# A change to a kernel

A Trainium2 kernel in raw Bass. Each change is traced through the code before it is run; then its result is given, and at the end why.

## The inputs

From the reference program:

~~~python
kernel_name = 'mk_sandwich_d2_jaxref_r8_7dfe58'
~~~

The reference program's inputs, by name, type and shape:

~~~text
L0_attn_hidden_states: float32 [1, 1024, 512]
L0_attn_Wq: float32 [512, 512]
L0_attn_Wk: float32 [128, 512]
L0_attn_Wv: float32 [128, 512]
L0_attn_Wo: float32 [512, 512]
L0_ffn_gate_w: int32 [512, 1792]
L0_ffn_gate_z: int32 [4, 1792]
L0_ffn_gate_s: float32 [4, 1792]
L0_ffn_up_w: int32 [512, 1792]
L0_ffn_up_z: int32 [4, 1792]
L0_ffn_up_s: float32 [4, 1792]
L0_ffn_down_w: int32 [1792, 512]
L0_ffn_down_z: int32 [14, 512]
L0_ffn_down_s: float32 [14, 512]
L1_attn_in_proj_w: float32 [18560, 512]
L1_attn_conv_w: float32 [10240, 1, 4]
L1_attn_conv_b: float32 [10240]
L1_attn_dt_bias: float32 [128]
L1_attn_A_log: float32 [128]
L1_attn_D: float32 [128]
L1_attn_norm_w: float32 [8192]
L1_attn_out_proj_w: float32 [512, 8192]
L1_ffn_W_gate: float32 [1376, 512]
L1_ffn_W_up: float32 [1376, 512]
L1_ffn_W_down: float32 [512, 1376]
~~~

## The kernel

This version passes the check below. Parts that the changes do not touch are left out, as marked.

~~~python
from contextlib import ExitStack
import numpy as np
import concourse.bass as bass
from concourse import mybir
F32 = mybir.dt.float32
I32 = mybir.dt.int32
ALU = mybir.AluOpType
ACT = mybir.ActivationFunctionType
AX = mybir.AxisListType
BF16 = mybir.dt.bfloat16
P = 128
S = 1024
D = 512
NT = S // P
KD = D // P
HALF = 512
NH, NKV, HD = 32, 8, 16
REP = NH // NKV
TOPK = 128
ROUNDS = TOPK // 8
# ... lines 21 to 29 stand in the diff
FORCE = 0
KEYS = [(TILE_ORDER[u // REP] + 1) * P for u in range(UNITS)]
SC_AT = [sum(KEYS[:u]) for u in range(UNITS)]
EPS = 1e-5
LOW = -1.0e30
MH, MP, MN, MG = 128, 64, 128, 8
INTER = MH * MP
GC = INTER // MG
GH = MH // MG
CT = GC // P
TAPS = 4
NORMS = 4
def build_program(nc, a, out):
    ctx = ExitStack()
    def sem(name):
        return ctx.enter_context(nc.semaphore(name))
    def psum(name, shape):
        return ctx.enter_context(nc.psum_tensor(name, shape, F32))
    def allocator(stack):
        def sb(name, shape, dt=F32):
            return stack.enter_context(nc.sbuf_tensor(name, shape, dt))
        return sb
    sb = allocator(ctx)
    pA, pB, pC, pD = (psum(n, [P, 2 * HALF]) for n in ("pA", "pB", "pC", "pD"))
    x_res = sb("x_res", [P, NT, D])
    xT = sb("xT", [P, KD, S])
    y_acc = sb("y_acc", [P, NT, D])
    ident = sb("ident", [P, P])
    tri_le = sb("tri_le", [P, P])
    tri_gt = sb("tri_gt", [P, P])
    ones = sb("ones", [P, P])
    stats = sb("stats", [P, NT, 6])
    mean_var = sb("mean_var", [P, NT, 2])
    var_eps = sb("var_eps", [P, NT])
    std = sb("std", [P, NT])
    rstd = sb("rstd", [P, NT])
    with ExitStack() as st:
        s_ = allocator(st)
        cosT = s_("cosT", [P, S])
        sinT = s_("sinT", [P, S])
        w_qk = s_("w_qk", [P, 4, KD, P])
        w_o = s_("w_o", [P, KD, D])
        qT = s_("qT", [P, S])
        kT = s_("kT", [P, S])
        v_all = s_("v_all", [P, NT, NKV, HD + 1])
# ... lines 75 to 83 stand in the diff
        future_h = s_("future_h", [P, P], BF16)
        tabs = s_("tabs", [P, 5, SELECTING])
        st6 = s_("st6", [P, SELECTING, 6])
        mean, sd, slope, neg_thr, thr, tmp = (s_(n, [P, SELECTING])
                                              for n in ("mean", "sd", "slope", "neg_thr", "thr", "tmp"))
        cur, lo, hi, gap = (s_(n, [P, SELECTING, 2]) for n in ("cur", "lo", "hi", "gap"))
        m_up, m_down = (s_(n, [P, SELECTING], I32) for n in ("m_up", "m_down"))
        cand = s_("cand", [P, SELECTING, 9])
        hot, hot2 = (s_(n, [P, SELECTING, 8]) for n in ("hot", "hot2"))
        iota8 = s_("iota8", [P, 8])
        good_n = s_("good_n", [1, 16], I32)
        good_min = s_("good_min", [1, 1], I32)
        top8 = s_("top8", [P, 8])
        row_max = s_("row_max", [P, UNITS])
        neg_max = s_("neg_max", [P, UNITS])
        inv_sum = s_("inv_sum", [P, REP])
    with ExitStack() as st:
        s_ = allocator(st)
        q_gu_i = s_("q_gu_i", [P, 2, 2, KD, P], I32)
        q_gu_z = s_("q_gu_z", [P, 2, 2, KD, P], I32)
        q_gu_s = s_("q_gu_s", [P, 2, 2, KD, P])
        q_d_i = s_("q_d_i", [P, 2, D], I32)
        q_d_z = s_("q_d_z", [P, 2, D], I32)
# ... lines 107 to 109 left out
        ff_gate = s_("ff_gate", [P, S])
        ff_h = s_("ff_h", [P, 2, S])
    with ExitStack() as st:
        s_ = allocator(st)
# ... lines 114 to 128 left out
        conv_in = s_("conv_in", [P, 2, TAPS - 1 + S])
        conv_out = s_("conv_out", [P, 2, S])
        bT = s_("bT", [P, S])
        cT = s_("cT", [P, S])
# ... lines 133 to 163 left out
    exp_ready = sem("exp_ready")
    probs_ready = sem("probs_ready")
    probs_turned = sem("probs_turned")
# ... lines 167 to 175 left out
    def dve_linker(dve):
        count = [0]
        def link(ins):
            count[0] += 1
            ins.then_inc(dve_step, 1)
            dve.wait_ge(dve_step, count[0])
# ... lines 182 to 209 left out
    def pe_turn_x(pe, n):
        for t in range(NT):
# ... lines 212 to 215 left out
            for k in range(KD):
                last = nc.tensor.transpose(dst[:, k * P:(k + 1) * P], y_acc[:, t, k * P:(k + 1) * P], ident[:, :])
# ... lines 218 to 225 left out
    def credit(eng, s, n):
        eng.sem_inc(s, n)
# ... lines 228 to 233 left out
    var_ln = [sem("var_known_a"), sem("var_known_b")]
    sd_ready = [sem("sd_ready_a"), sem("sd_ready_b")]
    sd_step = sem("sd_step")
    thr_ready = [sem("thr_ready_a"), sem("thr_ready_b")]
    act_counted = sem("act_counted")
    dve_counted = sem("dve_counted")
    pick_step = sem("pick_step")
    below_masked = sem("below_masked")
    below_ready = sem("below_ready")
    best_taken = sem("best_taken")
    good_summed = sem("good_summed")
    good_total = sem("good_total")
    good_read = sem("good_read")
    strike_step = sem("strike_step")
    chosen = sem("chosen")
    keep_ready = sem("keep_ready")
    def unit(u):
        return TILE_ORDER[u // REP], u % REP
    def keys(u):
        return (unit(u)[0] + 1) * P
    def scores_of(u):
        return sc[:, SC_AT[u]:SC_AT[u] + keys(u)]
# ... lines 256 to 262 stand in the diff
        sp.dma_start(x_res[:, :, :], a["x"]).then_inc(x_loaded, 16)
        for dst, src in ((ident, "ident"), (tri_le, "tri_le"), (tri_gt, "tri_gt"), (ones, "ones"),
                         (cosT, "cosT"), (sinT, "sinT")):
            sp.dma_start(dst[:, :], a[src]).then_inc(const_loaded, 16)
        sp.dma_start(tabs[:, :, :], a["tabs"]).then_inc(const_loaded, 16)
        sp.dma_start(w_v[:, :, :], a["w_v"]).then_inc(const_loaded, 16)
        sp.dma_start(w_o[:, :, :], a["w_o"]).then_inc(const_loaded, 16)
        with sp.Fori(0, NKV) as g:
            sp.wait_ge(qk_used, g + 1)
            sp.dma_start(w_qk[:, :], a["w_qk"][bass.ds(g, 1)].rearrange("a p m k c -> (a p) m k c"))\
                .then_inc(wqk_loaded, 16)
    def attn_pe(pe):
        pe.wait_ge(const_loaded, CONSTS)
        pe_turn_x(pe, 0)
        pe.wait_ge(xT_ready, NT)
        for t in range(NT):
            if t >= 2:
                pe.wait_ge(v_copied, t - 1)
            dst = pB[:, (t % 2) * HALF:(t % 2) * HALF + P]
            for k in range(KD):
                last = nc.tensor.matmul(dst, xT[:, k, t * P:(t + 1) * P], w_v[:, k, :],
                                        start=(k == 0), stop=(k == KD - 1))
            last.then_inc(v_ready, 1)
        pe.wait_ge(v_copied, NT)
        with pe.Fori(0, NKV) as g:
            pe.wait_ge(wqk_loaded, 16 * (g + 1))
            pe.wait_ge(good_read, 2 * g + 1)
            for m in range(4):
                ps = (pA, pB)[m % 2]
                if m < 2:
                    pe.wait_ge(scores_used, g * UNITS + 2)
# ... lines 294 to 302 left out
            pe.wait_ge(masks_ready, 2)
            for u in range(UNITS):
                t, h = unit(u)
                if u < 2:
                    pe.wait_ge(rope_used, 4 * g + 3 + u)
                else:
                    pe.wait_ge(scores_used, g * UNITS + u + 1)
                ps = (pA, pB)[u % 2]
                n = keys(u)
                for c in range(0, n, HALF):
                    e = min(n, c + HALF)
                    nc.tensor.matmul(ps[:, c:e], qT[HD * 2 * h:HD * 2 * (h + 1), t * P:(t + 1) * P],
                                     kT[HD * 2 * h:HD * 2 * (h + 1), c:e], start=True, stop=(e < n))
                nc.tensor.matmul(ps[:, n - P:n], ident_h[:, :], future_h[:, :], start=False, stop=True)\
                    .then_inc(scores_ready, 1)
            def flag(b):
                pe.wait_ge(good_summed, 2 * g + b + 1)
                pe.wait_ge(good_read, 2 * g + b + 1)
                lo_, hi_, _ = BATCHES[b]
                nc.tensor.matmul(pA[0:1, 0:hi_ - lo_], ones[:, 0:1], tmp[:, lo_ - REP:hi_ - REP],
                                 start=True, stop=True).then_inc(good_total, 1)
            def turn(u):
# ... lines 325 to 334 stand in the diff
                nk = keys(u) // P
                pe.wait_ge(probsT_ready, g * UNITS + u + 2)
                if h == 0:
                    pe.wait_ge(heads_used, g * NT + j + 1)
                at = (j % 2) * HALF + h * (HD + 1)
                for k in range(nk):
                    last = nc.tensor.matmul(pD[:, at:at + HD + 1], pT[:, u % 2, k, :],
# ... lines 342 to 348 stand in the diff
                turn(u)
                if u >= 1:
                    weigh(u - 1)
            weigh(UNITS - 1)
        pe.wait_ge(heads_used, NKV * NT + 2)
        for t in range(NT):
            if t >= 2:
                pe.wait_ge(ao_ready, t - 1)
            dst = pA[:, (t % 2) * HALF:(t % 2 + 1) * HALF]
            for k in range(KD):
                last = nc.tensor.transpose(dst[:, k * P:(k + 1) * P], y_acc[:, t, k * P:(k + 1) * P], ident[:, :])
            last.then_inc(ao_turned, 1)
        for t in range(NT):
            pe.wait_ge(ao_ready, t + 1)
            if t >= 2:
                pe.wait_ge(wo_copied, t - 1)
            dst = pB[:, (t % 2) * HALF:(t % 2 + 1) * HALF]
            for k in range(KD):
                last = nc.tensor.matmul(dst, xT[:, k, t * P:(t + 1) * P], w_o[:, k, :],
                                        start=(k == 0), stop=(k == KD - 1))
            last.then_inc(wo_done, 1)
    def attn_act(act):
# ... lines 371 to 377 left out
        credit(act, exp_ready, UNITS)
        credit(act, act_counted, 2)
        credit(act, probsT_ready, 1)
        with act.Fori(0, NKV) as g:
            def deviation(b):
                lo, hi, _ = BATCHES[b]
                s = slice(lo - REP, hi - REP)
                act.wait_ge(var_ln[b], g + 1)
                nc.scalar.activation(sd[:, s], sd[:, s], ACT.Ln).then_inc(sd_step, 1)
                act.wait_ge(sd_step, 2 * g + b + 1)
                nc.scalar.activation(sd[:, s], sd[:, s], ACT.Exp, scale=0.5).then_inc(sd_ready[b], 1)
            def count(b, i):
                lo, _, mid = BATCHES[b]
                act.wait_ge(thr_ready[b], g * SEARCH + i + 1)
                done = g * SEARCH * sum(N_ACT) + counts_before(N_ACT, b, i)
                for u in range(lo, mid):
                    act.wait_ge(act_counted, done + u - lo + 1)
                    nc.scalar.activation(junk[:, (u - lo + counts_before(N_ACT, b, i)) % 2, 0:keys(u)], scores_of(u),
                                         ACT.Sign, bias=neg_thr[:, u - REP:u - REP + 1],
                                         accum_out=cur[:, u - REP, 1:2]).then_inc(act_counted, 1)
            def exponentials(u):
                if u < REP:
# ... lines 400 to 408 stand in the diff
                if u >= 2:
                    act.wait_ge(heads_ready, g * UNITS + u - 1)
                n = keys(u)
# ... lines 412 to 428 stand in the diff
            nc.scalar.activation(xT[:, :, t * P:(t + 1) * P], src, ACT.Copy).then_inc(ao_ready, 1)
        for t in range(NT):
            act.wait_ge(wo_done, t + 1)
            nc.scalar.activation(y_acc[:, t, :], pB[:, (t % 2) * HALF:(t % 2 + 1) * HALF], ACT.Copy).then_inc(wo_copied, 1)
        act_std(act, 1)
        act_std(act, 2)
    def attn_pool(pool):
        with pool.Fori(0, NKV) as g:
            def lower(u):
# ... lines 438 to 457 stand in the diff
        dve_norm_into(dve, link, 0, 0)
        dve.wait_ge(v_copied, NT)
        dve.wait_ge(const_loaded, CONSTS)
        nc.vector.tensor_copy(ident_h[:, :], ident[:, :]).then_inc(masks_ready, 1)
        link(nc.vector.tensor_tensor(zb[:, 0, 0:P], tri_le[:, :], ident[:, :], ALU.subtract))
        nc.vector.tensor_scalar(future_h[:, :], zb[:, 0, 0:P], LOW, None, ALU.mult).then_inc(masks_ready, 1)
        for k in range(8):
# ... lines 465 to 475 stand in the diff
            def step(ins):
                steps[0] += 1
                ins.then_inc(pick_step, 1)
                dve.wait_ge(pick_step, g * PICK_STEPS + steps[0])
            nc.vector.tensor_copy(v_grp[:, :, :], v_all[:, :, bass.ds(g, 1), :].rearrange("p t a d -> p (t a) d"))
            for m, dst in ((0, qT), (1, kT)):
                dve.wait_ge(rope_q, 4 * g + 2 * m + 1)
                nc.vector.tensor_tensor(zb[:, 0, :], pA[:, :], cosT[:, :], ALU.mult).then_inc(rope_used, 1)
                dve.wait_ge(rope_q, 4 * g + 2 * m + 2)
                nc.vector.tensor_tensor(zb[:, 1, :], pB[:, :], sinT[:, :], ALU.mult).then_inc(rope_used, 1)
                dve.wait_ge(rope_used, 4 * g + 2 * m + 2)
                nc.vector.tensor_tensor(dst[:, :], zb[:, 0, :], zb[:, 1, :], ALU.add).then_inc(qkT_ready, 1)
                dve.wait_ge(qkT_ready, 2 * g + m + 1)
            dve.sem_inc(qk_used, 1)
            def take(u):
                dve.wait_ge(scores_ready, g * UNITS + u + 1)
                dve.wait_ge(exp_ready, g * UNITS + u + 1)
                nc.vector.tensor_scalar(scores_of(u), (pA, pB)[u % 2][:, 0:keys(u)], 1.0, None, ALU.mult, ALU.max,
                                        accum_out=row_max[:, u:u + 1]).then_inc(scores_used, 1)
            def sample(u):
                dve.wait_ge(scores_used, g * UNITS + u + 3)
                return nc.vector.bn_stats(st6[:, u - REP, :], scores_of(u)[:, 0:min(SAMPLE, keys(u) - P)])
            def variance(b):
                lo, hi, _ = BATCHES[b]
                s = slice(lo - REP, hi - REP)
                nc.vector.tensor_tensor(mean[:, s], st6[:, s, 1], st6[:, s, 4], ALU.add)
                step(nc.vector.tensor_tensor(sd[:, s], st6[:, s, 2], st6[:, s, 5], ALU.add))
                nc.vector.tensor_scalar(mean[:, s], mean[:, s], 0.5, None, ALU.mult)
                nc.vector.scalar_tensor_tensor(out=sd[:, s], in0=sd[:, s], scalar=1e-20, in1=inv_n[:, s],
                                               op0=ALU.max, op1=ALU.mult).then_inc(var_ln[b], 1)
            def first_thresholds(b):
                lo_, hi_, _ = BATCHES[b]
                s = slice(lo_ - REP, hi_ - REP)
                dve.wait_ge(sd_ready[b], g + 1)
                nc.vector.tensor_tensor(slope[:, s], it[:, s], sd[:, s], ALU.mult)
                step(nc.vector.tensor_tensor(tmp[:, s], zt[:, s], sd[:, s], ALU.mult))
                step(nc.vector.tensor_tensor(cur[:, s, 0], tmp[:, s], mean[:, s], ALU.add))
                nc.vector.tensor_scalar(neg_thr[:, s], cur[:, s, 0], -1.0, None, ALU.mult).then_inc(thr_ready[b], 1)
                nc.vector.scalar_tensor_tensor(out=lo[:, s, 0], in0=sd[:, s], scalar=-6.0, in1=mean[:, s],
                                               op0=ALU.mult, op1=ALU.add)
                nc.vector.scalar_tensor_tensor(out=hi[:, s, 0], in0=sd[:, s], scalar=6.0, in1=mean[:, s],
                                               op0=ALU.mult, op1=ALU.add)
                nc.vector.tensor_copy(lo[:, s, 1], n_seen[:, s])
                step(nc.vector.memset(hi[:, s, 1], 0.0))
            def count(b, i):
                _, hi_, mid = BATCHES[b]
                before = counts_before(N_DVE, b, i)
# ... lines 523 to 529 stand in the diff
                lo_, hi_, mid = BATCHES[b]
                s, s_act = slice(lo_ - REP, hi_ - REP), slice(lo_ - REP, mid - REP)
# ... lines 532 to 538 stand in the diff
                step(nc.vector.tensor_scalar(m_down[:, s], cur[:, s, 1], AIM, None, ALU.is_lt))
                apart(dve)
                nc.vector.copy_predicated(lo[:, s, :], wide(m_up), cur[:, s, :])
                step(nc.vector.copy_predicated(hi[:, s, :], wide(m_down), cur[:, s, :]))
                if i == 0:
                    step(nc.vector.scalar_tensor_tensor(out=tmp[:, s], in0=cur[:, s, 1], scalar=AIM, in1=slope[:, s],
                                                        op0=ALU.subtract, op1=ALU.mult))
                    step(nc.vector.tensor_tensor(cur[:, s, 0], cur[:, s, 0], tmp[:, s], ALU.add))
                elif i < SEARCH - 1:
                    step(nc.vector.tensor_tensor(gap[:, s, :], hi[:, s, :], lo[:, s, :], ALU.subtract))
                    step(nc.vector.reciprocal(tmp[:, s], gap[:, s, 1]))
                    step(nc.vector.scalar_tensor_tensor(out=tmp[:, s], in0=lo[:, s, 1], scalar=AIM, in1=tmp[:, s],
                                                        op0=ALU.subtract, op1=ALU.mult))
                    step(nc.vector.tensor_tensor(tmp[:, s], tmp[:, s], gap[:, s, 0], ALU.mult))
                    step(nc.vector.tensor_tensor(cur[:, s, 0], lo[:, s, 0], tmp[:, s], ALU.subtract))
                else:
                    nc.vector.tensor_copy(cur[:, s, :], hi[:, s, :])
                    step(nc.vector.tensor_scalar(m_up[:, s], lo[:, s, 1], TOPK + 0.25, None, ALU.is_lt))
                    apart(dve)
                    step(nc.vector.copy_predicated(cur[:, s, :], wide(m_up), lo[:, s, :]))
                    step(nc.vector.tensor_copy(cand[:, s, 0], cur[:, s, 0]))
                if i < SEARCH - 1:
                    nc.vector.tensor_scalar(neg_thr[:, s], cur[:, s, 0], -1.0, None, ALU.mult)\
                        .then_inc(thr_ready[b], 1)
            def mask_below(u):
                dve.wait_ge(best_taken, g * SELECTING + u - REP + 1)
                nc.vector.tensor_scalar(zb[:, (u - REP) % 3, 0:keys(u)], scores_of(u), cur[:, u - REP, 0:1], LOW,
                                        ALU.is_ge, ALU.mult).then_inc(below_masked, 1)
            def best_below(u):
                dve.wait_ge(below_ready, g * SELECTING + u - REP + 1)
                apart(dve)
                nc.vector.max(cand[:, u - REP, 1:9], zb[:, (u - REP) % 3, 0:keys(u)]).then_inc(best_taken, 1)
            def strike_out(u):
                s_u, w_u, m_u = scores_of(u), zb[:, 0, 0:keys(u)], zb[:, 1, 0:keys(u)]
# ... lines 573 to 585 left out
                nc.vector.memset(thr[:, u - REP:u - REP + 1], LOW / 8)
# ... lines 587 to 590 left out
            def choose(b):
                lo_, hi_, _ = BATCHES[b]
                n = hi_ - lo_
                s = slice(lo_ - REP, hi_ - REP)
                dve.wait_ge(best_taken, g * SELECTING + hi_ - REP + 3)
                wide = lambda x: x[:, s].rearrange("p (u a) -> p u a", a=1).to_broadcast([P, n, 8])
                eight = iota8[:, :].rearrange("p (a k) -> p a k", a=1).to_broadcast([P, n, 8])
                step(nc.vector.tensor_scalar(tmp[:, s], cur[:, s, 1], -1.0, float(TOPK), ALU.mult, ALU.add))
                step(nc.vector.tensor_tensor(hot[:, s, :], eight, wide(tmp), ALU.is_equal))
                nc.vector.tensor_tensor(hot2[:, s, :], hot[:, s, :], cand[:, s, 1:9], ALU.mult)
                step(nc.vector.tensor_tensor(hot[:, s, :], hot[:, s, :], cand[:, s, 0:8], ALU.mult))
                nc.vector.tensor_reduce(tmp[:, s], hot2[:, s, :], AX.X, ALU.add)
                step(nc.vector.tensor_reduce(thr[:, s], hot[:, s, :], AX.X, ALU.add))
                nc.vector.tensor_tensor(tmp[:, s], tmp[:, s], thr[:, s], ALU.is_lt).then_inc(good_summed, 1)
                dve.wait_ge(good_total, 2 * g + b + 1)
                nc.vector.tensor_copy(good_n[0:1, 0:n], pA[0:1, 0:n]).then_inc(good_read, 1)
                dve.wait_ge(good_read, 2 * g + b + 2)
                step(nc.vector.tensor_reduce(good_min[0:1, 0:1], good_n[0:1, 0:n], AX.X, ALU.min))
                apart(dve)
                least = nc.vector.value_load(good_min[0:1, 0:1], min_val=0, max_val=P)
                with dve.If(least < P + FORCE):
                    for u in range(lo_, hi_):
                        found = nc.vector.value_load(good_n[0:1, u - lo_:u - lo_ + 1], min_val=0, max_val=P)
                        with dve.If(found < P + FORCE):
                            strike_out(u)
# ... lines 616 to 625 stand in the diff
                at = (j % 2) * HALF
                o = pD[:, at:at + REP * (HD + 1)].rearrange("p (h d) -> p h d", h=REP)
                nc.vector.reciprocal(inv_sum[:, :], o[:, :, HD]).then_inc(inv_ready, 1)
                dve.wait_ge(inv_ready, g * NT + j + 1)
                dst = y_acc[:, t, bass.ds(g * (REP * HD), REP * HD)].rearrange("p (h d) -> p h d", h=REP)
                nc.vector.tensor_tensor(dst, o[:, :, 0:HD],
                                        inv_sum[:, :].rearrange("p (h a) -> p h a", a=1).to_broadcast([P, REP, HD]),
                                        ALU.mult).then_inc(heads_used, 1)
# ... lines 634 to 665 stand in the diff
            for i in range(a1 - a0):
                u = b0 + i
                if u < b1:
# ... lines 669 to 681 stand in the diff
            assert steps[0] == PICK_STEPS, steps[0]
        dve.wait_ge(wo_copied, NT)
        dve_residual(dve, link, 1)
    def ffn_plan(name, nf, quant, w_gu_src, w_d_src, norm):
        names = ("gu_raw_used", "d_raw_used", "gu_ready", "d_ready", "gu_used",
                 "d_used", "gate_ready", "silu_ready", "up_ready", "h_ready", "down_ready", "added", "dq_step")
        sems = {s: sem(f"{name}_{s}") for s in names}
        for s in ("gu_loaded", "d_loaded"):
            sems[s] = [sem(f"{name}_{s}_{p}") for p in ("even", "odd")]
        return dict(sems, nf=nf, quant=quant, gu=w_gu_src, d=w_d_src, norm=norm, pairs=(nf - 1) // 2)
    def ffn_steps(eng, f, step, first, tail):
        first()
        with eng.Fori(0, f["pairs"]) as j:
            for p in range(2):
                step(2 * j + 1 + p, (1 + p) % 2, j + p)
        for it in range(2 * f["pairs"] + 1, f["nf"]):
            tail(it, it % 2, it // 2)
    def ffn_loads(sp, f):
        gu_free = f["gu_raw_used"] if f["quant"] else f["gu_used"]
        d_free = f["d_raw_used"] if f["quant"] else f["d_used"]
        def load(it, par, nth):
            sp.wait_ge(gu_free, it + 1)
# ... lines 704 to 723 left out
    def ffn_pe(pe, f):
# ... lines 725 to 739 left out
        def down(it, par, nth):
# ... lines 741 to 745 left out
            for t in range(NT):
                pe.wait_ge(f["added"], it * NT + t + 1)
                ps = (pC, pD)[t // 2 % 2][:, (t % 2) * HALF:(t % 2 + 1) * HALF]
                nc.tensor.matmul(ps, ff_h[:, par, t * P:(t + 1) * P], w_d[:, par, :], start=True, stop=True)\
                    .then_inc(f["down_ready"], 1)
        def step(it, par, nth):
            gate_up(it, par, nth)
            down(it - 1, 1 - par, nth - 1 + par)
        ffn_steps(pe, f, step, lambda: gate_up(0, 0, 0), step)
        down(f["nf"] - 1, (f["nf"] - 1) % 2, (f["nf"] - 1) // 2)
    def ffn_act(act, f):
        act_copy_xT(act, f["norm"])
        credit(act, f["silu_ready"], 1)
# ... lines 759 to 763 left out
    def ffn_dve(dve, f, link):
        dve.wait_ge(xn_turned, (f["norm"] + 1) * NT)
        link(nc.vector.memset(y_acc[:, :, :], 0.0))
        credit(dve, f["h_ready"], 1)
        credit(dve, f["added"], 4)
        credit(dve, f["gu_used"], 2)
        credit(dve, f["d_used"], 2)
        if f["quant"]:
            credit(dve, f["gu_raw_used"], 2)
            credit(dve, f["d_raw_used"], 2)
# ... lines 774 to 800 left out
        def add_down(it, par):
            for t in range(NT):
                dve.wait_ge(f["down_ready"], it * NT + t + 1)
                ps = (pC, pD)[t // 2 % 2][:, (t % 2) * HALF:(t % 2 + 1) * HALF]
# ... lines 805 to 812 left out
        def step(it, par, nth):
            hidden(it, par)
            unpack_gu(it + 1, 1 - par, nth + par)
            add_down(it - 1, 1 - par)
            unpack_d(it + 1, 1 - par, nth + par)
# ... lines 818 to 820 left out
        ffn_steps(dve, f, step if f["quant"] else tail, first, tail)
# ... lines 822 to 864 left out
    def mamba_pe(pe):
# ... lines 866 to 874 left out
        for ps, tri in ((pB, tri_le), (pC, tri_gt), (pD, ones)):
# ... lines 876 to 880 left out
        credit(pe, m["quad_done"], 2)
        credit(pe, m["decay_raw"], 2)
        with pe.Fori(0, MG) as g:
# ... lines 884 to 892 left out
            def turn_hs(c):
                ps = (pB, pC)[c % 2]
                pe.wait_ge(m["silu_ready"], g * NC + c + 2)
                pe.wait_ge(m["hs_copied"], g * CT + c + 1)
                for z in range(NT):
                    last = nc.tensor.transpose(ps[:, z * P:(z + 1) * P], conv_out[:, c % 2, z * P:(z + 1) * P], ident[:, :])
# ... lines 899 to 913 left out
            def turn_g(z):
# ... lines 915 to 919 left out
                for c in range(CT):
                    last = nc.tensor.transpose(pC[:, c * P:(c + 1) * P], y_tok[:, c * P:(c + 1) * P], ident[:, :])
# ... lines 922 to 931 left out
            for z in range(NT):
# ... lines 933 to 944 left out
                nc.tensor.transpose(pD[:, P:2 * P], bT[:, tok], ident[:, :]).then_inc(m["cb_raw"], 1)
# ... lines 946 to 968 left out
                if z:
                    turn_g(z - 1)
                    pe.wait_ge(m["gT_ready"], g * NT + z + 1)
                    for half in range(2):
                        last = nc.tensor.matmul(pC[:, half * HALF:(half + 1) * HALF], cT[:, tok],
# ... lines 974 to 976 left out
                if z < NT - 1:
# ... lines 978 to 981 left out
                    for half in range(2):
                        last = nc.tensor.matmul(pC[:, half * HALF:(half + 1) * HALF], b_tok[:, :],
# ... lines 984 to 987 left out
    def mamba_act(act):
# ... lines 989 to 993 left out
        nc.scalar.activation(x_dt[:, :], x_dt[:, :], ACT.Exp, scale=-1.0).then_inc(m["dt_act"], 1)
        nc.scalar.activation(a_neg[:, :], a_neg[:, :], ACT.Exp).then_inc(m["dt_act"], 1)
# ... lines 996 to 998 left out
        for dst, ps in ((e_start, pB), (e_end, pC), (e_chunk, pD)):
            nc.scalar.activation(dst[:, :, :].rearrange("p t h -> p (t h)"), ps[:, :], ACT.Exp)\
                .then_inc(m["decays_ready"], 1)
        credit(act, m["hbc_used"], 2)
        credit(act, m["gate_w_used"], 1)
        credit(act, m["proj_copied"], 2)
        credit(act, m["silu_ready"], 1)
        credit(act, m["hs_copied"], 2)
        credit(act, m["gate_silu"], 1)
        credit(act, m["gT_ready"], 1)
        credit(act, m["decay_ready"], 2)
        with act.Fori(0, MG) as g:
# ... lines 1011 to 1017 left out
            def copy_hs(c):
                act.wait_ge(m["turned"], g * CT + c + 1)
                nc.scalar.activation(hs[:, :, c * P:(c + 1) * P], (pB, pC)[c % 2][:, :].rearrange("p (z c) -> p z c", c=P),
# ... lines 1021 to 1034 left out
            def group_norm(z):
# ... lines 1036 to 1042 left out
                nc.scalar.activation(grp_rstd[:, :], ln_v[:, :], ACT.Exp, scale=-0.5).then_inc(m["rstd_ready"], 1)
            def copy_gT(z):
# ... lines 1045 to 1047 left out
                nc.scalar.activation(gT[:, :, :].rearrange("p c t -> p (c t)"), pC[:, :], ACT.Copy)\
                    .then_inc(m["gT_ready"], 1)
            for z in range(NT):
# ... lines 1051 to 1062 left out
                for j in range(NQ):
# ... lines 1064 to 1067 left out
                    nc.scalar.activation(decay[:, j % 2].rearrange("p h l -> p (h l)"), ps, ACT.Exp)\
# ... lines 1069 to 1073 left out
    def mamba_pool(pool):
        pool.wait_ge(m["dtA_ready"], 1)
        pool.wait_ge(m["dt_step"], 5)
        credit(pool, m["skip_ready"], 1)
# ... lines 1078 to 1108 left out
    def mamba_dve(dve, link):
# ... lines 1110 to 1131 left out
        credit(dve, m["conv_w_used"], 1)
        credit(dve, m["bc_used"], 1)
        credit(dve, m["out_w_used"], 1)
        credit(dve, m["conv_ready"], 2)
        credit(dve, m["g_ready"], 1)
        credit(dve, m["y_read"], 1)
        credit(dve, m["out_added"], 1)
        with dve.Fori(0, MG) as g:
            dve.wait_ge(m["conv_w_loaded"], 16 * (g + 1))
            for c in range(NC):
# ... lines 1142 to 1148 left out
                nc.vector.tensor_scalar(o, conv_in[:, c % 2, TAPS - 1:TAPS - 1 + S], w_conv[:, c, TAPS - 1:TAPS],
                                        w_conv[:, c, TAPS:TAPS + 1], ALU.mult, ALU.add).then_inc(m["conv_step"], 1)
                for k in range(TAPS - 2, -1, -1):
                    dve.wait_ge(m["conv_step"], own + TAPS - 1 - k)
                    ins = nc.vector.scalar_tensor_tensor(out=o, in0=conv_in[:, c % 2, k:k + S],
# ... lines 1154 to 1162 left out
            def variance(z):
                dve.wait_ge(m["sq_ready"], g * NT + z + 1)
                nc.vector.tensor_scalar(ssq[:, :], ssq[:, :], 1.0 / GC, EPS, ALU.mult, ALU.add).then_inc(m["v_ready"], 1)
# ... lines 1166 to 1173 left out
            for z in range(NT):
                dve.wait_ge(m["cb_raw"], g * NT + z + 1)
                nc.vector.tensor_tensor(cb[:, :], pD[:, 0:P], tri_le[:, :], ALU.mult).then_inc(m["cb_ready"], 1)
                if z:
                    variance(z - 1)
# ... lines 1179 to 1186 left out
                if z:
# ... lines 1188 to 1190 left out
                    nc.vector.tensor_tensor(by_head(y_off[:, :]), by_head(pC[:, :]), bcast(heads(e_start, z, g), MP),
# ... lines 1192 to 1204 left out
                if z < NT - 1:
                    if z:
# ... lines 1207 to 1210 left out
                        nc.vector.tensor_tensor(state[:, :], pC[:, :], state[:, :], ALU.add).then_inc(m["state_ready"], 1)
                    else:
                        dve.wait_ge(m["state_raw"], g * (NT - 1) + z + 1)
                        nc.vector.tensor_copy(state[:, :], pC[:, :]).then_inc(m["state_ready"], 1)
                else:
                    dve.sem_inc(m["y_step"], 1)
            variance(NT - 1)
# ... lines 1218 to 1221 left out
    def _(sp):
# ... lines 1223 to 1232 left out
    def _(pe):
# ... lines 1234 to 1238 left out
    def _(act):
# ... lines 1240 to 1249 left out
    def _(pool):
# ... lines 1251 to 1253 left out
    def _(dve):
# ... lines 1255 to 1267 left out
def rope_constants():
    inv = (1.0 / np.float32(10000.0) ** (np.arange(0, HD, 2, dtype=np.float32) / HD)).astype(np.float32)
    freqs = np.outer(np.arange(S, dtype=np.float32), inv).astype(np.float32)
    emb = np.concatenate([freqs, freqs], axis=-1)
    sign = np.where(np.arange(HD) < HD // 2, -1.0, 1.0).astype(np.float32)
    cos, sin = np.zeros((2, P, S), np.float32)
# ... lines 1274 to 1277 left out
def search_tables():
# ... lines 1279 to 1281 left out
    tabs = np.zeros((P, 5, SELECTING), np.float32)
    for i in range(SELECTING):
# ... lines 1284 to 1289 left out
def lay_out(x, wq, wk, wv, wo, gate_w, gate_z, gate_s, up_w, up_z, up_s, down_w, down_z, down_s,
# ... lines 1291 to 1294 left out
    arrays = {
        "x": x.reshape(NT, P, D).transpose(1, 0, 2),
        "ident": np.eye(P, dtype=np.float32), "ones": np.ones((P, P), np.float32),
# ... lines 1298 to 1350 left out
def kernel(**inputs):
# ... lines 1352 to 1357 left out
    out = nc.dram_tensor("out_dram", (S, D), F32, kind="ExternalOutput").ap()
    build_program(nc, aps, out.rearrange("(t p) d -> p t d", p=P))
    r = _run(nc, [{n + "_dram": w for n, w in arrays.items()}], core_ids=[0])
    return r.results[0]["out_dram"].reshape(1, S, D)
~~~

## The check

Each version is built for the chip and then run in the instruction-level simulator with its race detector on. The run must end, and the outputs must be finite and agree with the reference within bounds. A version can fail by a data race, a semaphore race, a deadlock, NaN or inf, wrong values, a read of memory that it has not written, or a refusal by the build. The simulator fills memory that was never written with NaN and refuses most reads of bytes that still belong to an earlier tile.

## Change 1, to the kernel above

~~~diff
--- before.py
+++ after.py
@@ -21,9 +21,15 @@
 UNITS = NT * REP
 SELECTING = UNITS - REP
 TILE_ORDER = [0, 7, 5, 2, 1, 6, 4, 3]
-BATCHES = ((4, 20, 15), (20, 32, 29))
+BATCHES = ((4, 20, 12), (20, 32, 27))
 FLAG_B_AT = 17
 SEARCH = 5
+EARLY = 3
+PER_ROUND = 4
+COUNT_ORDER = [(0, i) for i in range(EARLY)] + [(b, i + (EARLY if b == 0 else 0)) for i in range(SEARCH)
+                                                for b in (1, 0) if b or i + EARLY < SEARCH]
+LATE_EVERY = 5
+EXPS = 3
 AIM = 124.5
 SAMPLE = 256
 PICK_STEPS = 90
@@ -75,9 +81,9 @@
         v_grp = s_("v_grp", [P, NT, HD + 1])
         sc = s_("sc", [P, sum(KEYS)])
         zb = s_("zb", [P, 3, S])
-        kb = s_("kb", [P, 2, S])
+        dve_junk = s_("dve_junk", [P, 2, S], BF16)
         junk = s_("junk", [P, 2, S], BF16)
-        ex = s_("ex", [P, 2, S])
+        ex = s_("ex", [P, EXPS, S])
         w_v = ex[:, 0, 0:KD * P].rearrange("p (k c) -> p k c", k=KD)
         pT = s_("pT", [P, 2, NT, P])
         ident_h = s_("ident_h", [P, P], BF16)
@@ -256,7 +262,7 @@
     N_ACT = [mid - lo for lo, _, mid in BATCHES]
     N_DVE = [hi - mid for _, hi, mid in BATCHES]
     def counts_before(n, b, i):
-        return i * sum(n) + (n[0] if b else 0)
+        return sum(n[b_] for b_, _ in COUNT_ORDER[:COUNT_ORDER.index((b, i))])
     def batch_of(u):
         return 0 if u < BATCHES[1][0] else 1
     def attn_loads(sp):
@@ -325,10 +331,10 @@
                 if u < REP:
                     pe.wait_ge(exp_ready, g * UNITS + UNITS + u + 1)
                 else:
-                    pe.wait_ge(probs_ready, g * SELECTING + u - REP + 3)
+                    pe.wait_ge(probs_ready, g * SELECTING + u - REP + 1)
                 pe.wait_ge(probsT_ready, g * UNITS + u + 1)
                 for k in range(keys(u) // P):
-                    last = nc.tensor.transpose(pC[:, k * P:(k + 1) * P], ex[:, u % 2, k * P:(k + 1) * P], ident[:, :])
+                    last = nc.tensor.transpose(pC[:, k * P:(k + 1) * P], ex[:, u % EXPS, k * P:(k + 1) * P], ident[:, :])
                 last.then_inc(probs_turned, 1)
             def weigh(u):
                 j, h = divmod(u, REP)
@@ -342,7 +348,7 @@
                                             v_grp[:, k, :], start=(k == 0), stop=(k == nk - 1))
                 last.then_inc(heads_ready, 1)
             for u in range(UNITS):
-                if u == BATCHES[0][0]:
+                if u == EXPS - 1:
                     flag(0)
                 if u == FLAG_B_AT:
                     flag(1)
@@ -400,9 +406,9 @@
                     act.wait_ge(neg_max_ready, g + 1)
                 elif u == BATCHES[0][0] or u == BATCHES[1][0]:
                     act.wait_ge(chosen, 2 * g + batch_of(u) + 1)
-                if u >= 2:
-                    act.wait_ge(probs_turned, g * UNITS + u - 1)
-                nc.scalar.activation(ex[:, u % 2, 0:keys(u)], scores_of(u), ACT.Exp, bias=neg_max[:, u:u + 1],
+                if u >= EXPS:
+                    act.wait_ge(probs_turned, g * UNITS + u - EXPS + 1)
+                nc.scalar.activation(ex[:, u % EXPS, 0:keys(u)], scores_of(u), ACT.Exp, bias=neg_max[:, u:u + 1],
                                      scale=1.0 / float(np.sqrt(HD))).then_inc(exp_ready, 1)
             def copy_probs(u):
                 act.wait_ge(probs_turned, g * UNITS + u + 1)
@@ -412,17 +418,16 @@
                 nc.scalar.activation(pT[:, u % 2, 0:n // P, :], pC[:, 0:n].rearrange("p (n c) -> p n c", c=P),
                                      ACT.Copy).then_inc(probsT_ready, 1)
             deviation(0)
-            count(0, 0)
-            deviation(1)
-            count(1, 0)
-            for i in range(1, SEARCH):
-                count(0, i)
-                count(1, i)
+            for b, i in COUNT_ORDER:
+                if (b, i) == (1, 0):
+                    deviation(1)
+                count(b, i)
+            for u in range(EXPS - 1):
+                exponentials(u)
             for u in range(UNITS):
-                exponentials(u)
-                if u >= 1:
-                    copy_probs(u - 1)
-            copy_probs(UNITS - 1)
+                if u + EXPS - 1 < UNITS:
+                    exponentials(u + EXPS - 1)
+                copy_probs(u)
         for t in range(NT):
             act.wait_ge(ao_turned, t + 1)
             src = pA[:, (t % 2) * HALF:(t % 2 + 1) * HALF].rearrange("p (k c) -> p k c", k=KD)
@@ -438,20 +443,8 @@
                 z = zb[:, (u - REP) % 3, 0:keys(u)]
                 pool.wait_ge(below_masked, g * SELECTING + u - REP + 1)
                 nc.gpsimd.tensor_tensor(z, scores_of(u), z, ALU.add).then_inc(below_ready, 1)
-            def drop(u):
-                e = ex[:, u % 2, 0:keys(u)]
-                pool.wait_ge(keep_ready, g * SELECTING + u - REP + 1)
-                pool.wait_ge(exp_ready, g * UNITS + UNITS + u + 1)
-                nc.gpsimd.tensor_tensor(e, e, kb[:, u % 2, 0:keys(u)], ALU.mult).then_inc(probs_ready, 1)
-            (a0, a1, _), (b0, b1, _) = BATCHES
-            for u in range(a0, a1):
+            for u in range(REP, UNITS):
                 lower(u)
-            for i in range(a1 - a0):
-                if b0 + i < b1:
-                    lower(b0 + i)
-                drop(a0 + i)
-            for u in range(b0, b1):
-                drop(u)
     def attn_dve(dve, link):
         link(nc.vector.memset(v_all[:, :, :, HD:HD + 1], 1.0))
         dve.wait_ge(x_loaded, 16)
@@ -465,11 +458,10 @@
             link(nc.vector.memset(iota8[:, k:k + 1], float(k)))
         credit(dve, heads_used, 2)
         credit(dve, best_taken, 3)
-        credit(dve, dve_counted, 3)
+        credit(dve, dve_counted, 2)
         credit(dve, qk_used, 1)
         credit(dve, scores_used, 2)
         credit(dve, good_read, 1)
-        credit(dve, probs_ready, 2)
         zt, it, inv_n, half_n, n_seen = (tabs[:, i, :] for i in range(5))
         with dve.Fori(0, NKV) as g:
             steps = [0]
@@ -523,7 +515,7 @@
                 done = g * SEARCH * sum(N_DVE) + before
                 for u in range(mid, hi_):
                     dve.wait_ge(dve_counted, done + u - mid + 1)
-                    nc.vector.tensor_scalar(zb[:, (before + u - mid) % 3, 0:keys(u)], scores_of(u),
+                    nc.vector.tensor_scalar(dve_junk[:, (before + u - mid) % 2, 0:keys(u)], scores_of(u),
                                             cur[:, u - REP, 0:1], None, ALU.is_ge, ALU.add,
                                             accum_out=cur[:, u - REP, 1:2]).then_inc(dve_counted, 1)
             def narrow(b, i):
@@ -532,7 +524,7 @@
                 pair = [P, hi_ - lo_, 2]
                 wide = lambda mask: mask[:, s].rearrange("p (u a) -> p u a", a=1).to_broadcast(pair)
                 dve.wait_ge(act_counted, g * SEARCH * sum(N_ACT) + counts_before(N_ACT, b, i) + N_ACT[b] + 2)
-                dve.wait_ge(dve_counted, g * SEARCH * sum(N_DVE) + counts_before(N_DVE, b, i) + N_DVE[b] + 3)
+                dve.wait_ge(dve_counted, g * SEARCH * sum(N_DVE) + counts_before(N_DVE, b, i) + N_DVE[b] + 2)
                 step(nc.vector.scalar_tensor_tensor(out=cur[:, s_act, 1], in0=cur[:, s_act, 1], scalar=0.5,
                                                     in1=half_n[:, s_act], op0=ALU.mult, op1=ALU.add))
                 nc.vector.tensor_scalar(m_up[:, s], cur[:, s, 1], AIM, None, ALU.is_ge)
@@ -616,10 +608,11 @@
                         with dve.Else():
                             dve.nop()
                 dve.sem_inc(chosen, 1)
-            def keep(u):
-                dve.wait_ge(probs_ready, g * SELECTING + u - REP + 1)
-                nc.vector.tensor_scalar(kb[:, u % 2, 0:keys(u)], scores_of(u), thr[:, u - REP:u - REP + 1], None,
-                                        ALU.is_ge).then_inc(keep_ready, 1)
+            def drop(u):
+                e = ex[:, u % EXPS, 0:keys(u)]
+                dve.wait_ge(exp_ready, g * UNITS + UNITS + u + 1)
+                nc.vector.scalar_tensor_tensor(out=e, in0=scores_of(u), scalar=thr[:, u - REP:u - REP + 1], in1=e,
+                                               op0=ALU.is_ge, op1=ALU.mult).then_inc(probs_ready, 1)
             def finish_tile(j):
                 t = TILE_ORDER[j]
                 dve.wait_ge(heads_ready, g * UNITS + j * REP + REP)
@@ -634,32 +627,41 @@
             (a0, a1, _), (b0, b1, _) = BATCHES
             for u in range(a0):
                 take(u)
-            for b in range(2):
-                for u in range(*BATCHES[b][:2]):
-                    take(u)
-                    if u > BATCHES[b][0]:
-                        sample(u - 1)
-                step(sample(BATCHES[b][1] - 1))
-                if b:
-                    first_thresholds(0)
-                    count(0, 0)
-                variance(b)
+            def search(b, i):
+                if i:
+                    narrow(b, i - 1)
+                else:
+                    first_thresholds(b)
+                count(b, i)
+            for u in range(a0, a1):
+                take(u)
+                if u > a0:
+                    sample(u - 1)
+            step(sample(a1 - 1))
+            variance(0)
+            for u in range(b0, b1):
+                take(u)
+                if u > b0:
+                    sample(u - 1)
+                if (u - b0) % PER_ROUND == 0 and (u - b0) // PER_ROUND < EARLY:
+                    search(0, (u - b0) // PER_ROUND)
+            step(sample(b1 - 1))
+            variance(1)
             nc.vector.tensor_scalar(neg_max[:, :], row_max[:, :], -1.0 / float(np.sqrt(HD)), None, ALU.mult)\
                 .then_inc(neg_max_ready, 1)
-            first_thresholds(1)
-            for i in range(SEARCH):
-                if i:
-                    count(0, i)
-                    narrow(1, i - 1)
-                count(1, i)
-                narrow(0, i)
+            late = COUNT_ORDER[COUNT_ORDER.index((0, SEARCH - 1)) + 2:]
+            for b, i in COUNT_ORDER[EARLY:-len(late)]:
+                search(b, i)
+            narrow(0, SEARCH - 1)
             mask_below(a0)
             mask_below(a0 + 1)
-            narrow(1, SEARCH - 1)
             for u in range(a0, a1):
                 if u + 2 < a1:
                     mask_below(u + 2)
                 best_below(u)
+                if (u - a0 + 1) % LATE_EVERY == 0 and (u - a0 + 1) // LATE_EVERY <= len(late):
+                    search(*late[(u - a0 + 1) // LATE_EVERY - 1])
+            narrow(1, SEARCH - 1)
             choose(0)
             mask_below(b0)
             mask_below(b0 + 1)
@@ -669,13 +671,13 @@
                     if u + 2 < b1:
                         mask_below(u + 2)
                     best_below(u)
-                keep(a0 + i)
+                drop(a0 + i)
                 if i >= 2 and (i - 2) % REP == 0:
                     finish_tile((a0 + i) // REP - 1)
                 if i == FLAG_B_AT - a0 - 1:
                     choose(1)
             for u in range(b0, b1):
-                keep(u)
+                drop(u)
                 if (u - 2) % REP == 0:
                     finish_tile(u // REP - 1)
             finish_tile(NT - 1)
~~~

### Trace

1. Hunks in order.
 - Constants: `BATCHES` split points become 12 and 27. New are `EARLY`, `PER_ROUND`, `COUNT_ORDER`, `LATE_EVERY` and `EXPS`.
 - SBUF: `kb` goes, `dve_junk` (bf16, 2 slots) comes, `ex` has 3 slots.
 - `counts_before` sums along `COUNT_ORDER`.
 - PE `turn`: `probs_ready` offset 3 becomes 1, slot `u % EXPS`; `flag(0)` moves to u = 2.
 - ACT: exponentials run two ahead, count order changes.
 - Pool: `drop` goes, only `lower` stays.
 - DVE credits: `dve_counted` 3 to 2, `probs_ready` credit removed.
 - DVE `count` writes `dve_junk`; `narrow` waits +2.
 - DVE `keep` becomes `drop`, one fused op on `ex`.
 - DVE schedule: searches interleave with `take`, late ones with `best_below`.

2. Space. Per partition, `kb` frees 2·1024·4 = 8192 B. `dve_junk` takes 2·1024·2 = 4096 B and the third `ex` slot 4096 B. Net growth is 0, so the allocation total stays. `w_v` aliases slot 0 of `ex`, columns 0..511, still inside.

3. `COUNT_ORDER` by hand: (0,0),(0,1),(0,2),(1,0),(0,3),(1,1),(0,4),(1,2),(1,3),(1,4); ten entries. `late` starts at index 6+2 = 8: (1,3),(1,4). The slice `[3:-2]` is (1,0),(0,3),(1,1),(0,4),(1,2). DVE issues (0,0),(0,1),(0,2) at u = 20, 24, 28, then the slice, then the late pair at u = 8 and 13 (u−a0+1 = 5 and 10; 15 gives 3 > 2). This is the same order as `for b, i in COUNT_ORDER` on ACT. Each batch narrows 0..3 inside `search` and 4 explicitly. The multiset of `step` calls is unchanged, so 90 stands.

4. Does the threshold handshake block? ACT count(0,0) waits `thr_ready[0]` ≥ 5g+1 from `first_thresholds(0)`, which waits `sd_ready[0]` from `deviation(0)`, fed by `variance(0)` before the second take loop. Then narrow(0,0) and narrow(0,1) feed counts 1 and 2. ACT's `deviation(1)` waits `var_ln[1]`; DVE reaches `variance(1)` after search(0,2), needing only (0,1) counted. Afterwards each DVE `narrow` waits on a count that ACT reaches earlier in its order. During the early searches PE only waits for `scores_used`, delayed but never withheld. No cycle.

5. Do early counts see all scores? `step(sample(19))` follows `wait_ge(scores_used, g*UNITS + u + 3)` with u = 19; credit 2 makes that 20 takes. ACT's reads follow through `thr_ready`. The takes running meanwhile write other ranges of `sc`. Closed.

6. Count slots. N_ACT = 8+7 = 15, N_DVE = 8+5 = 13. DVE count k (global) waits `dve_counted` ≥ k+1; with credit 2 this means counts 0..k−2 are done, the last user of slot k%2. Suspicion: 65 counts per g is odd and the slot index omits g. At g = 1, k = 65 takes slot 0, while k = 64 also had slot 0 and the wait covers only 0..63. It closes: narrow(1,4) waits g·65 + 60 + 5 + 2, every count of that g. ACT's 75 is odd too. There, narrow(1,4) waits all 75 `act_counted`, and the later `thr_ready[0]` for the next g carries that order to ACT. The mid-g wait in `narrow`, credit plus batch counts, matches too.

7. bf16 `dve_junk` with `accum_out` fp32: the elementwise output is 0 or 1, exact in bf16, and the sum goes to fp32 `cur`. ACT's `junk` is of the same form. The write is in SBUF, so the narrow PSUM write rule does not apply. Whether a builder check objects to a bf16 main output is not printed; the accumulator itself is not low precision.

8. `zb` now serves only rope, masks and strikes. Late searches inside the `best_below` loop no longer touch it. `mask_below(u)` waits `best_taken`, credit 3, for the slot used three earlier. Across g, `choose(1)` waits 28+3, all taken. `narrow(1, …)` touches only batch 1 slices of `cur`, `lo`, `hi`, `tmp`, while the masks read batch 0 of `cur`, finished by the `step` at the end of narrow(0,4). `choose(0)` follows narrow(1,4). Batch 1 masks come after that.

9. `drop` on DVE: `(sc >= thr) * e`, out in place over `e`. Both tensor inputs and the pointer scalar start at partition 0, so the Trainium skill's different-quadrant hang for two SBUF inputs does not apply. Who wrote `e`? `exp_ready` ≥ 32g+32+u+1 with credit 32 means exp(u) done. `thr` comes from `choose`; lines 587 to 590 of `strike_out` are left out, and `keep` also read `thr` right after `choose`, with a wait on pool progress that did not order it.

10. PE transposes after `probs_ready` ≥ 28g+u−3. With no credit, drop(4) makes 1, the value turn(4) at g = 0 needs; drop(31) makes 28. The removed credit and the changed offset agree. Slot reuse: exp(u) waits `probs_turned` ≥ 32g+u−2, so turns 0..u−3 are done. exp(3) waits for turn 0. Across g, slot 0 was last used by u = 30, and copy_probs(31) has already waited for all 32 turns.

11. Start of the output pipeline. ACT: exp 0, 1, 2, copy 0, exp 3, copy 1, then exp(4) waits `chosen` ≥ 2g+1. PE: turn 0, turn 1, weigh 0, then `flag(0)` before turn(2). copy 1 needs only turn 1; weigh 0 needs only copy 0. `flag(0)` waits `good_summed` from choose(0), whose earlier DVE work needs nothing later from PE. With flag left at u = 4, turn(3) would have waited on copy 2, behind exp(4), a cycle; the move to u = 2 avoids it. `pA` is free, all takes being finished before `good_summed`.

12. Middle. choose(1) runs at i = 12 after drop(16). PE must reach `flag(1)` before turn(17): turn 16 needs drop 16 and copy 15, weigh 15 needs copy 15. drop(16) needs exp(16), issued in ACT trip 14 before exp(20)'s wait on `chosen` in trip 18. weigh(12) needs `heads_used` ≥ 8g+4, that is tiles 0 and 1 after credit 2; finish_tile(1) runs after drop(10) and needs weigh(7), which PE reaches with turn(8). No cycle. All 12 batch 1 `best_below` calls end at i = 11, so strikes on `zb` do not meet them.

13. End. finish_tile(4) after drop(22) needs weigh(19), at PE trip 20, needing drop(20). weigh(28) needs tiles 0..5; finish_tile(5) follows drop(26), which needs exp(26) and turns 0..23. finish_tile(7) waits for all weighs, so all drops have read `sc` before the next g's takes; Pool's reads precede `best_below`, and ACT's are covered by `exp_ready` in `take`.

14. Values: the mask is the same comparison and the counts use the same formula for either engine. The contents of `half_n` are left out of print; `half_n[:, s_act]` for the smaller ACT share is a prefix of what was used. No fault was found. The riskiest new access is DVE's in-place write of `ex`, closed by the `exp_ready` wait before it and `probs_ready` without credit after it. The forecast is a pass, with the bf16 output and the unprinted lines as the remaining doubt.

Verdict before the run: it passes the check (chance of passing: 88 in 100).

### Result

The version passed the check.

## Why change 1 passed

A near version deadlocked:

~~~text
DeadlockException: Deadlock detected!
simulate(): machine quiescent with 14 timeline(s) still parked — deadlock:
  Core 0: DVE waits for PE, PE waits for ACT, ACT waits for DVE.
  The program has branches, so an instruction said to be still to come may never run.
  Core 0: DVE is stuck at I-5944 (TensorCopy, kernel.py:598): good_total (Sem148) is 0 and must be >= 1. PE I-684 (Matmult, kernel.py:328) would add 1, but comes 3 instructions after I-679, where PE is stuck; 1 more instruction would add to it.
[cut]
~~~

From that version to this one:

~~~diff
--- before.py
+++ after.py
@@ -349,5 +349,5 @@
                 last.then_inc(heads_ready, 1)
             for u in range(UNITS):
-                if u == BATCHES[0][0]:
+                if u == EXPS - 1:
                     flag(0)
                 if u == FLAG_B_AT:
~~~

The place most likely to break is the start of the output pipeline. With `EXPS = 3`, ACT issues exp 0, 1, 2, copy 0, exp 3, copy 1 and then exp(4), which waits for `chosen`. Copy 2 stands behind exp(4).

`turn(3)` waits for `probsT_ready` of at least 32g+4. With credit 1 that means copies 0 to 2. `flag(0)` must therefore come before `turn(3)` on PE, because `choose(0)` waits for its `good_total` before `dve.sem_inc(chosen, 1)`. `if u == EXPS - 1:` puts it before `turn(2)`, after `turn(1)` and `weigh(0)`.

The near version kept `if u == BATCHES[0][0]:`, which is u = 4 and follows `turn(3)`. Its message shows DVE at a TensorCopy needing `good_total` of 1, the matmul that adds 1 still 3 instructions after PE's stuck I-679, and PE waiting for ACT and ACT for DVE. PE's wait is likely the `probsT_ready` wait of `turn(3)`; the message does not name it.

The rule comes from the code: each engine's waits block its later instructions, so an increment must not stand behind a wait that depends on it. A flag at u = 3 should also work by this count (not run).

On a chip. No chip run of this version is shown, and a pass in the simulator leaves that open.

The trace in hindsight. The forecast was right. Step 11 decided it; it even named the cycle at u = 4, which the near run confirms.

Two false steps. Step 11: "weigh 0 needs only copy 0". `weigh(0)` has h = 0, so it also waits for `heads_used` of at least 8g+1. After credit 2 that asks for 8g−1 finished tiles, which the earlier groups supply, so the conclusion stands. Step 14: "the counts use the same formula for either engine". ACT sums `Sign`, which `narrow` turns into a count with 0.5 and `half_n`, while DVE sums `is_ge` directly; what is unchanged is each engine's own formula, and the units that moved from ACT to DVE change formula.

Step 9 rested on left-out lines of `strike_out` for `thr`, and step 14 on the unprinted contents of `half_n`. The pass settles for the simulator the bf16 output of step 7 and the use of `half_n`; it settles `thr` only as far as `strike_out`, which stands under a branch, was run, and that is not shown.

To carry over. When a change deepens one engine's run-ahead across a wait, find the instructions queued behind that wait and check that every increment the wait depends on is issued before another engine needs any of them.
